# A change to a kernel

A Trainium2 kernel in raw Bass. Each change is traced through the code before it is run; then its result is given, and at the end why.

## The inputs

From the reference program:

~~~python
kernel_name = 'mk_xattn_ffn_d2_seqx_r4_8f49d8'
~~~

The reference program's inputs, by name, type and shape:

~~~text
x: float32 [8, 256, 256]
ctx_768: float32 [8, 256, 192]
mask_BxS_bf1: bool [8, 256]
mask_BxS2_bf1: bool [8, 256]
L0_xattn_Wq: float32 [256, 128]
L0_xattn_Wk: float32 [192, 128]
L0_xattn_Wv: float32 [192, 256]
L0_xattn_W_film_in: float32 [256, 512]
L0_xattn_b_film_in: float32 [512]
L0_xattn_W_film_out: float32 [256, 512]
L0_xattn_b_film_out: float32 [512]
L0_xattn_g_norm_in: float32 [256]
L0_xattn_b_norm_in: float32 [256]
L0_xattn_g_norm_out: float32 [256]
L0_xattn_b_norm_out: float32 [256]
L0_xattn_g_ffn: float32 [256]
L0_xattn_b_ffn: float32 [256]
L0_xattn_W1: float32 [256, 1024]
L0_xattn_b1: float32 [1024]
L0_xattn_W2: float32 [1024, 256]
L0_xattn_b2: float32 [256]
L0_xattn_log_dt: float32 [256]
L0_xattn_A_re: float32 [256, 64]
L0_xattn_A_im: float32 [256, 64]
L0_xattn_C_re: float32 [256, 64]
L0_xattn_C_im: float32 [256, 64]
L0_xattn_D_skip: float32 [256]
L0_xattn_mod_gate: float32 []
L0_ffn_q_nw: float32 [255, 256]
L0_ffn_q_nb: float32 [255]
L0_ffn_q_w1: float32 [256, 256, 16]
L0_ffn_q_b1: float32 [256, 16]
L0_ffn_q_w2: float32 [256, 16, 256]
L0_ffn_q_b2: float32 [256, 256]
L0_ffn_k_nw: float32 [255, 256]
L0_ffn_k_nb: float32 [255]
L0_ffn_k_w1: float32 [256, 256, 16]
L0_ffn_k_b1: float32 [256, 16]
L0_ffn_k_w2: float32 [256, 16, 256]
L0_ffn_k_b2: float32 [256, 256]
L0_ffn_v_nw: float32 [255, 256]
L0_ffn_v_nb: float32 [255]
L0_ffn_v_w1: float32 [256, 256, 16]
L0_ffn_v_b1: float32 [256, 16]
L0_ffn_v_w2: float32 [256, 16, 256]
L0_ffn_v_b2: float32 [256, 256]
L0_ffn_f_nw: float32 [255, 256]
L0_ffn_f_nb: float32 [255]
L0_ffn_f_w1: float32 [256, 256, 16]
L0_ffn_f_b1: float32 [256, 16]
L0_ffn_f_w2: float32 [256, 16, 256]
L0_ffn_f_b2: float32 [256, 256]
L1_xattn_wq: float32 [256, 256]
L1_xattn_bq: float32 [256]
L1_xattn_wk: float32 [192, 256]
L1_xattn_bk: float32 [256]
L1_xattn_wv: float32 [192, 256]
L1_xattn_bv: float32 [256]
L1_xattn_wo: float32 [256, 256]
L1_xattn_bo: float32 [256]
L1_ffn_router_w: float32 [256, 8]
L1_ffn_router_bias: float32 []
L1_ffn_gate_w: float32 [8, 256, 128]
L1_ffn_up_w: float32 [8, 256, 128]
L1_ffn_down_w: float32 [8, 128, 256]
L1_ffn_s_gate_w: float32 [256, 512]
L1_ffn_s_up_w: float32 [256, 512]
L1_ffn_s_down_w: float32 [512, 256]
~~~

## The kernel

This version passes the check below. Parts that the changes do not touch are left out, as marked.

~~~python
from contextlib import ExitStack
import numpy as np
import concourse.bass as bass
from concourse import mybir
ALU = mybir.AluOpType
ACT = mybir.ActivationFunctionType
AX_X = mybir.AxisListType.X
F32 = mybir.dt.float32
BF16 = mybir.dt.bfloat16
I32 = mybir.dt.int32
U8 = mybir.dt.uint8
P = 128
B = 8
S = 256
D = 256
DCTX = 192
CP = DCTX // 2
ST = S // P
DC = D // P
# ... lines 20 to 25 left out
NEG_MASK = -1e30
NEG_TAKEN = -3e38
EPS = 1e-5
NN, NL, LW, DEPTH = 255, 256, 16, 8
H1, DH1 = 16, 16
NE, EI, TOPE = 8, 128, 4
# ... lines 32 to 42 left out
GH = GL * LW
# ... lines 44 to 50 left out
def reached(eng, signal, i, k=None):
    eng.wait_ge(signal.s, i * signal.per + (signal.per if k is None else k))
# ... lines 53 to 73 left out
        self.eng, self.s, self.base, self.per, self.n = eng, handle, turn * per, per, 0
# ... lines 75 to 78 left out
    def wait(self, n=None):
# ... lines 80 to 89 left out
        self.nc, self.ctx, self.dram, self.own = nc, ctx, dram, []
        self.x = self.sb(ctx, "x_tokens", [P, NT, D])
        self.ctxT = self.sb(ctx, "ctx_T", [CP, 2, B * S])
# ... lines 93 to 104 left out
    def sb(self, ctx, name, shape, dt=F32, side="left"):
        return ctx.enter_context(self.nc.sbuf_tensor(name, shape, dt, side=side))
# ... lines 107 to 130 left out
        self.own = []
# ... lines 132 to 141 left out
PARTS = 2 * 32 + 1
BIAS = 5 * D
class FirstWeights:
    LOADS, LATE = 16, 6
    def __init__(self, core, ctx):
        self.dram = core.dram
        def sb(name, shape, dt=F32):
            return core.sb(ctx, "a_" + name, shape, dt)
        wq = sb("wq", [P, DC, P])
        wk = sb("wk", [CP, 2, P])
        wv = sb("wv", [CP, 2, D])
        film = [sb("film_in", [P, DC, 2 * D]), sb("film_out", [P, DC, 2 * D])]
        bias = sb("biases", [PARTS, BIAS])
# ... lines 155 to 165 left out
        self.loaded, self.late = core.lasting_sem("a_loaded"), core.lasting_sem("a_late_loaded")
    def load(self, sp):
        (wq, wk, wv, film, bias, gate, g_in, b_in, g_out, b_out, g_ffn, b_ffn, w1, b1, w2, dft,
         idft, vmask8, tmask8) = self.buffers
        def load(out, in_, signal=self.loaded):
            sp.dma_start(out, in_).then_inc(signal, 16)
        def split(name, p=P):
            return self.dram["L0_xattn_" + name].rearrange("(c p) n -> p c n", p=p)
        def spread(name, n=P):
            return self.dram["L0_xattn_" + name].partition_broadcast(n)
        load(wq[:], split("Wq"))
        load(wk[:], split("Wk", CP))
        load(wv[:], split("Wv", CP))
        load(vmask8[:], self.dram["mask_BxS2_bf1"].rearrange("b s -> (b s)")
             .partition_broadcast(P))
        load(tmask8[:], self.dram["mask_BxS_bf1"])
        load(gate[:], spread("mod_gate"))
        for n, name in enumerate(("b_film_in", "b_film_out")):
            load(bias[:, 2 * D * n:2 * D * (n + 1)], spread(name, PARTS))
        load(bias[:, 4 * D:], spread("b2", PARTS))
        for t, name in ((g_in, "g_norm_in"), (b_in, "b_norm_in"), (g_out, "g_norm_out"),
                        (b_out, "b_norm_out")):
            load(t[:], spread(name))
        for t, name in ((g_ffn, "g_ffn"), (b_ffn, "b_ffn"), (b1, "b1")):
            load(t[:], self.dram["L0_xattn_" + name])
        for n, name in enumerate(("W_film_in", "W_film_out")):
            load(film[n][:], split(name), self.late)
        load(dft[:], self.dram["dft"], self.late)
        load(idft[:], self.dram["idft"], self.late)
        load(w1[:], split("W1"), self.late)
        load(w2[:], split("W2"), self.late)
def first_stage(core, ctx, kr, ki, weights, leaves, tokens):
    nc, dram = core.nc, core.dram
    R = H0 * ST
    HALF = R // 2
    HD = D // 2
    with ExitStack() as own:
        def sb(name, shape, dt=F32):
            return core.sb(own, name, shape, dt)
# ... lines 205 to 208 left out
        loaded, late = weights.loaded, weights.late
        N_LOADS, N_LATE = weights.LOADS, weights.LATE
# ... lines 211 to 233 left out
        neg_mask, half = sb("a_neg_mask", [P, 1]), sb("a_minus_half", [P, ST])
# ... lines 235 to 242 left out
        xnT, qk, score = sb("a_xnT", [P, DC, S]), sb("a_qk", [P, 2, S]), sb("a_score", [P, R, S])
        top = sb("a_top", [P, R, TOPK])
# ... lines 245 to 260 left out
        xT_ps, xT_sb = sig("a_xT_ps"), sig("a_xT_sb")
        proj_ps, proj_sb = sig("a_proj_ps"), sig("a_proj_sb")
        v_ps, v_sb = sig("a_v_ps"), sig("a_v_sb")
# ... lines 264 to 267 left out
        at_ps, at_sb = sig("a_attnT_ps"), sig("a_attnT_sb")
# ... lines 269 to 276 left out
        o_var, o_rs, o_sb, done = sig("a_o_var"), sig("a_o_rstd"), sig("a_o"), sig("a_done")
# ... lines 278 to 281 left out
        scale = float(DH0) ** -0.5
# ... lines 283 to 867 left out
                def values(f, g):
                    at = f * S + g * P
                    for c in range(2):
                        last = pe.matmul(pB[:, g, :], core.ctxT[:, c, at:at + P], wv[:, c, :],
                                         start=(c == 0), stop=(c == 1))
                    return last
# ... lines 874 to 1083 left out
    def __init__(self, core, ctx, name, kinds, tiles=ST, lasting=False):
        self.core, self.kinds, self.tiles = core, kinds, tiles
# ... lines 1086 to 1088 left out
        self.half = core.sb(ctx, name + "_minus_half", [P, tiles])
# ... lines 1090 to 1110 left out
GROUP = 8
# ... lines 1112 to 1114 left out
WORD = 23
WORDS = 2
assert UNITS - 1 <= WORD * WORDS
EXPONENT, FRACTION_BITS = 127, 23
XW = D + 4
# ... lines 1120 to 1158 left out
        do(pool.affine_select(out=self.tri[:], in_=self.tri[:], compare_op=ALU.is_gt, fill=0.0,
                              base=0, pattern=[[1, P]], channel_multiplier=-1))
# ... lines 1161 to 1165 left out
        do(pool.affine_select(out=here, in_=here, compare_op=ALU.is_ge, fill=0.0, base=0,
                              pattern=[[-WORD, WORDS]], channel_multiplier=1))
        do(pool.affine_select(out=here, in_=here, compare_op=ALU.is_ge, fill=0.0, base=WORD - 1,
                              pattern=[[WORD, WORDS]], channel_multiplier=-1))
        n = 0
        for width, step, base, by_row in ((2, P, 0, 1), (4, NL, 0, 0), (NT, P, 0, 1),
                                          (NG8, 1, 0, 0), (NG8, P, 0, 1)):
# ... lines 1173 to 1196 left out
        self.rows = core.dram["group_w"]
# ... lines 1198 to 1202 left out
        at = (f * PAIRS8 + pair) * P
        rows = self.rows[at:at + P]
# ... lines 1205 to 1218 left out
        self.earlier = core.sb(ctx, f"earlier_groups{nf}", [P, nf, NT + 1, NG8], BF16)
# ... lines 1220 to 1223 left out
        self.core, self.tokens, self.leaves = core, tokens, leaves
        self.places, self.rows, self.nw, self.xnT = places, rows, nw, xnT
        def sb(n, shape, dt=F32):
            return core.sb(ctx, "r_" + n, shape, dt)
# ... lines 1228 to 1236 left out
        self.loaded = [core.sem(f"r_loaded{f}") for f in range(self.NF)]
# ... lines 1238 to 1246 left out
        dram = self.core.dram
# ... lines 1248 to 1320 left out
        groups, earlier = self.places.groups, self.places.earlier
        dve.wait_ge(self.G_ps, n + 1)
        at = slice(b * ST, (b + 1) * ST)
# ... lines 1324 to 1376 left out
        self.core, self.leaf_i, self.weights = core, leaf_i, weights
# ... lines 1378 to 1392 left out
        self.core = core
        self.space = core.sb(ctx, "rows_ahead", [P, NT * D])
        self.rows = self.space[:].rearrange("p (b n t d) -> p b n t d", b=self.BATCHES, n=2, t=ST)
# ... lines 1396 to 1410 left out
def group_products(core, name, first, nf, leaves, weights, places, rows, beside, gelu=False,
                   tokens=None, ahead=None):
# ... lines 1413 to 1416 left out
        def sb(n, shape, dt=F32):
            return core.sb(own, f"{name}_{n}", shape, dt)
# ... lines 1419 to 1438 left out
        at = sb("at", [P, NT, NG8])
# ... lines 1440 to 1443 left out
        psY = [core.ps(own, f"{name}_psY{n}", [P, 512]) for n in range(3)]
# ... lines 1445 to 1979 left out
def token_attention(core, leaves, weights, places, rows, leaf_i, ahead):
    nc, dram = core.nc, core.dram
    MASKED, SLOTS4 = 127, 4
    with ExitStack() as own:
        def sb(n, shape, dt=F32):
            return core.sb(own, "t_" + n, shape, dt)
# ... lines 1986 to 1996 left out
        psO, psY = core.ps(own, "t_psO", [P, ST, D]), core.ps(own, "t_psY", [P, DC, S])
        psL, psF = core.ps(own, "t_psL", [P, 2, S]), core.ps(own, "t_psF", [P, 2, S])
        psG = core.ps(own, "t_psG", [P, ST, NG8 + 1])
        loaded, ready = core.sem("t_loaded"), core.sem("t_ready")
# ... lines 2001 to 2019 left out
        with nc.Block() as block:
# ... lines 2021 to 2067 left out
                def weigh(b):
                    act.wait_ge(max_sb, b + 1)
                    for t in range(ST):
                        last = act.activation(p[:, t, :], psS[:, t, :], ACT.Exp,
                                              bias=nmx[:, t:t + 1], scale=float(D) ** -0.5,
                                              accum_out=total[b % 2][:, t:t + 1])
                    last.then_inc(p_sb, 1)
# ... lines 2075 to 2097 left out
            def _(dve):
                def maximum(b):
                    do = Chain(dve, mchain, b, 1)
                    dve.wait_ge(s_ps, b + 1)
                    if b:
                        dve.wait_ge(p_sb, b)
                    do(dve.tensor_reduce(mx[:], psS[:], AX_X, ALU.max))
                    dve.tensor_scalar(nmx[:], mx[:], -float(D) ** -0.5, None, ALU.mult
                                      ).then_inc(max_sb, 1)
                    do.end()
# ... lines 2108 to 2128 left out
                def sides(b):
                    dve.wait_ge(l_ps, b + 1)
                    if b:
                        dve.wait_ge(f_ps, b)
# ... lines 2133 to 2136 left out
                def take(b):
# ... lines 2138 to 2143 left out
                    dve.tensor_copy(rows[:, at, leaf_at(3)], psG[:, :, NG8]).then_inc(g_sb, 1)
# ... lines 2145 to 2151 left out
                dve.memset(places.earlier[:, 0, 0, :], 0.0).then_inc(ready, 1)
                dve.wait_ge(loaded, 16 * 3)
                for c, k in enumerate((P, MASKED)):
                    dve.tensor_scalar(nb[0:k, c:c + 1], nb[0:k, c:c + 1], -1.0, None, ALU.mult
                                      ).then_inc(ready, 1)
                dve.wait_ge(ready, 3)
# ... lines 2158 to 2171 left out
            def _(pe):
# ... lines 2173 to 2196 left out
                def values(b):
                    pe.wait_ge(pT_sb, b + 1)
                    landed(pe, b, 2)
                    if b:
                        pe.wait_ge(y_sb, b)
                    for t in range(ST):
                        for c in range(ST):
                            last = pe.matmul(psO[:, t, :], pT[:, c, t * P:(t + 1) * P],
                                             qkv[b % SLOTS4][:, 2, c, :], start=(c == 0),
                                             stop=(c == ST - 1))
                    last.then_inc(o_ps, 1)
                def turn_y(b):
# ... lines 2209 to 2211 left out
                    transposes(psY, lambda t: rows[:, b * ST + t, 0:D]).then_inc(yT_ps, 1)
# ... lines 2213 to 2221 left out
                def follow(b):
# ... lines 2223 to 2229 left out
                    last.then_inc(f_ps, 1)
# ... lines 2231 to 2239 left out
                for k in range(B + 3):
                    a, b, c, d = k, k - 1, k - 2, k - 3
                    if c == 0:
                        pe.wait_ge(loaded, 16 * 3)
# ... lines 2244 to 2261 left out
QC = H1 // 4
HALVES = 2
SUM_ROW = DH1
def past(eng, signal, count):
# ... lines 2266 to 2280 stand in the diff
        wq, wk, wv, wo, bq, bk, bv, bo = self.buffers
# ... lines 2282 to 2296 stand in the diff
    QK_SLOTS = 3
    with ExitStack() as own:
# ... lines 2299 to 2304 stand in the diff
        v = [sb(f"v{n}", [P, ST, H1, 32]) for n in range(2)]
        top = sb("max", [P, QC, ST, P])
        probT = [sb(f"probT{c}", [P, 4, ST, S]) for c in range(QC)]
        attT = sb("attT", [P, QC, S])
        total = sb("total", [P, HALVES, ST, H1 // 2])
        att, attnT = sb("att", [P, ST, D]), sb("attnT", [P, DC, S])
        norms = Norms(core, own, "c", 1)
        psA = core.ps(own, "c_psA", [P, 4, ST, S])
        psY = [core.ps(own, f"c_psY{n}", [P, 2, S]) for n in range(4)]
        ready, blank = core.sem("c_ready"), core.sem("c_blank")
        ahead_ps, ahead_sb = core.sem("c_first_chunk_ps"), core.sem("c_first_chunk_sb")
        x_in = [core.sem(f"c_x_in{b}") for b in range(B)]
        sig = core.flag
        bias_in, norm, done = (sig("c_" + n) for n in ("bias_in", "norm", "done"))
        raw = [sb(f"raw{n}", [P, 2, ST, S]) for n in range(2)]
        xT_ps, xT_sb, v_ps, v_sb, at_ps, at_sb, f_ps = (
            sig("c_" + n) for n in ("xT_ps", "xT_sb", "v_ps", "v_sb", "at_ps", "at_sb", "f_ps"))
        q_ps, q_sb, k_ps, k_sb, m_ps, m_sb, o_ps, o_sb, t_ps, t_sb = (
            sig("c_" + n, HALVES) for n in ("q_ps", "q_sb", "k_ps", "k_sb", "max_ps", "max_sb",
                                            "o_ps", "o_sb", "t_ps", "t_sb"))
        scores, halved, copied, maxes = (sig("c_" + n, QC) for n in (
# ... lines 2326 to 2336 stand in the diff
                ahead.load(sp)
            @block.gpsimd
            def _(pool):
# ... lines 2340 to 2353 left out
                def front_bias(b):
                    reached(pool, norm, b)
                    pool.tensor_tensor(tiles(b), tiles(b),
                                       bo[:].unsqueeze(1).to_broadcast([P, ST, D]),
                                       ALU.add).then_inc(bias_in.s, 1)
# ... lines 2359 to 2373 stand in the diff
                for b in range(2, B):
                    front(b)
# ... lines 2376 to 2378 left out
                moe_front.root(pool, 0)
            @block.scalar
# ... lines 2381 to 2393 stand in the diff
                    if c >= 2:
                        reached(act, maxes, b, c - 1)
                    elif b:
                        reached(act, maxes, b - 1, c + 3)
                    act.activation(raw[c % 2][:], psA[:, 2:4], ACT.Copy).then_inc(copied.s, 1)
                def weigh(b, c):
                    reached(act, keyed, b, c + 1)
                    act.activation(probT[c][:], psA[:], ACT.Exp, scale=float(DH1) ** -0.5
# ... lines 2402 to 2418 stand in the diff
                queries(0, 0)
                queries(0, 1)
                for b in range(B + 2):
# ... lines 2422 to 2429 stand in the diff
                        weigh(p, 2)
# ... lines 2431 to 2453 stand in the diff
            def _(dve):
                def rows_of(b):
# ... lines 2456 to 2470 left out
                        reached(dve, xT_ps, b - 1)
                    norms.normal(dve, b, 0, xn, rows_of(b)).then_inc(norm.s, 1)
# ... lines 2473 to 2489 stand in the diff
                    dve.tensor_reduce(out[:, 2:4], raw[c % 2][:], AX_X, ALU.max
                                      ).then_inc(maxes.s, 1)
# ... lines 2492 to 2503 stand in the diff
                        o[:, :, :, 0:DH1],
                        total[:, n].unsqueeze(3).to_broadcast([P, ST, H1 // 2, DH1]),
                        ALU.mult).then_inc(t_sb.s, 1)
                    do.end()
                def finish(b):
# ... lines 2509 to 2515 stand in the diff
                dve.wait_ge(blank, 3)
                for t in v:
                    dve.memset(t[:, :, :, SUM_ROW:SUM_ROW + 1], 1.0).then_inc(blank, 1)
# ... lines 2519 to 2521 left out
                dve.wait_ge(loaded, 16 * N_LOADS)
                dve.wait_ge(ready, READY)
# ... lines 2524 to 2526 left out
                for b in range(B + 2):
                    pp, p, n = b - 2, b - 1, b + 1
                    if b == B:
# ... lines 2530 to 2613 stand in the diff
                def score_product(b, c):
                    q, k = qT[b % QK_SLOTS], kT[b % QK_SLOTS]
                    reached(pe, q_sb, b, c // 2 + 1)
                    reached(pe, k_sb, b, c // 2 + 1)
                    if c == 3:
                        reached(pe, exps, b, 1)
                    elif b:
                        reached(pe, exps, b - 1, c + 2)
                    elif c:
# ... lines 2623 to 2645 stand in the diff
                    q, k = qT[b % QK_SLOTS], kT[b % QK_SLOTS]
                    reached(pe, m_sb, b, c // 2 + 1)
                    if c < 2:
                        scores_read(b, c + 3)
                    elif b + 1 < B:
                        scores_read(b + 1, c - 1)
                    else:
# ... lines 2653 to 2659 stand in the diff
                def value_sums(b, n):
# ... lines 2661 to 2690 stand in the diff
                def shares_turned(b):
# ... lines 2692 to 2725 stand in the diff
                x_turned(0)
                query_product(0, 0)
                query_product(0, 1)
                for b in range(B + 2):
# ... lines 2730 to 2778 stand in the diff
NU = NH + NE
class MoeWeights:
    LOADS = 13
    def __init__(self, core, ctx):
        self.dram = core.dram
        def sb(n, shape, dt=F32):
            return core.sb(ctx, "m_" + n, shape, dt)
# ... lines 2786 to 2788 left out
        bias = sb("router_bias", [P, 1])
        lower = sb("lower", [P, NE, NE])
        self.buffers = gate, up, down, router, bias, lower
        self.loaded = core.lasting_sem("m_loaded")
    def load(self, sp):
        gate, up, down, router, bias, lower = self.buffers
        def load(out, in_):
            sp.dma_start(out, in_).then_inc(self.loaded, 16)
        def split(name):
            return self.dram["L1_ffn_" + name].rearrange("(c p) n -> p c n", p=P)
        load(router[:], split("router_w"))
        load(bias[:], self.dram["L1_ffn_router_bias"].partition_broadcast(P))
        load(lower[:].rearrange("p a b -> p (a b)"), self.dram["lower"].partition_broadcast(P))
        for t, name in ((gate, "gate_w"), (up, "up_w")):
            for c in range(DC):
                load(t[:, NH:NU, c, :], self.dram["L1_ffn_" + name][:, c * P:(c + 1) * P, :]
                     .rearrange("e p n -> p e n"))
                load(t[:, 0:NH, c, :], self.dram["L1_ffn_s_" + name][c * P:(c + 1) * P, :]
                     .rearrange("p (u n) -> p u n", n=P))
        load(down[:, NH:NU, :], self.dram["L1_ffn_down_w"].rearrange("e p n -> p e n"))
        load(down[:, 0:NH, :], split("s_down_w"))
class MoeFront:
    def __init__(self, core, ctx):
        def flag(n):
            return Signal(core.lasting_sem("m_" + n))
        self.core = core
        self.xn = core.sb(ctx, "m_xn", [P, MT, D])
        self.xnT = core.sb(ctx, "m_xnT", [P, DC, MS])
        self.norms = Norms(core, ctx, "m", 1, MT, lasting=True)
        self.norm, self.t_ps, self.t_sb = (flag(n) for n in ("norm", "t_ps", "t_sb"))
        self.ready, self.nchain, self.pchain = (core.lasting_sem("m_" + n) for n in (
# ... lines 2820 to 2829 left out
    def set_half(self, pool):
        pool.memset(self.norms.half[:], -0.5).then_inc(self.ready, 1)
        pool.wait_ge(self.ready, 1)
# ... lines 2833 to 2836 left out
    def chunk_turned(self, pe, out, c):
        for t in range(MT):
            last = pe.transpose(out[:, t * P:(t + 1) * P], self.xn[:, t, c * P:(c + 1) * P],
                                self.core.ident[:])
        return last
def moe(core, weights, front):
    nc, dram = core.nc, core.dram
    TURNS = B * S // MS
    with ExitStack() as own:
        def sb(n, shape, dt=F32):
            return core.sb(own, "m_" + n, shape, dt)
        gate, up, down, router, bias, lower = weights.buffers
        loaded, N_LOADS = weights.loaded, weights.LOADS
        xnT = front.xnT
        top = sb("max", [P, MT])
# ... lines 2852 to 2862 left out
        norm, t_ps, t_sb = front.norm, front.t_ps, front.t_sb
        r_ps, cen, exps, weights, shared, out_sb = (
            sig("m_" + n) for n in ("r_ps", "centred", "exps", "weights", "shared", "out_sb"))
# ... lines 2866 to 2871 left out
        with nc.Block() as block:
# ... lines 2873 to 2883 left out
            def _(act):
                def transposed(b):
                    reached(act, t_ps, b)
                    released(act, g_ps, b)
                    act.activation(xnT[:].rearrange("p c s -> p (c s)"),
                                   psX[:].rearrange("p t d -> p (t d)"), ACT.Copy
                                   ).then_inc(t_sb.s, 1)
# ... lines 2891 to 2905 left out
            def _(dve):
# ... lines 2907 to 2913 left out
                def router_weights(do, i):
# ... lines 2915 to 2936 left out
                    dve.tensor_tensor(wt[:], wt[:], total[:].unsqueeze(2).to_broadcast(e8),
                                      ALU.mult).then_inc(weights.s, 1)
# ... lines 2939 to 2978 left out
                dve.wait_ge(loaded, 16 * N_LOADS)
                in_turns(dve, step, TURNS)
            @block.tensor
            def _(pe):
# ... lines 2983 to 3032 left out
                pe.wait_ge(loaded, 16 * N_LOADS)
                in_turns(pe, step, TURNS)
def program(nc, dram):
    with ExitStack() as ctx:
        core = Core(nc, ctx, dram)
        leaf_i = core.sb(ctx, "leaf_rows", [P, NT, 4], I32)
        with ExitStack() as tables:
            leaves = Leaves(core, tables)
            tokens = TokenFactors(core, tables)
            with ExitStack() as first:
                kr = core.sb(first, "kernel_re", [P, 2, D])
                ki = core.sb(first, "kernel_im", [P, 2, D])
                weights = FirstWeights(core, first)
                core.phase(first_stage, first, kr, ki, weights, leaves, tokens)
            with ExitStack() as ffn:
                weights = GroupWeights(core, ffn)
                rows = core.sb(ffn, "token_rows", [P, NT, XW])
# ... lines 3050 to 3065 left out
def _layout(inputs):
# ... lines 3067 to 3084 left out
    def columns(v):
        return np.ascontiguousarray(v.reshape(-1, P).T)
    for n in ("L0_xattn_g_ffn", "L0_xattn_b_ffn", "L0_xattn_b1", "mask_BxS_bf1"):
        a[n] = columns(a[n])
    def padded(w):
        out = np.zeros((w.shape[0], H1, 32), w.dtype)
# ... lines 3091 to 3098 stand in the diff
    for n in ("L0_xattn_mod_gate", "L1_ffn_router_bias"):
        a[n] = a[n].reshape(1)
    return a
def _tables():
# ... lines 3103 to 3110 left out
    leaf_units = np.repeat(np.eye(GL), LW, axis=1)
    tri = np.triu(np.ones((P, P)), 1)
# ... lines 3113 to 3120 stand in the diff
    from concourse.bass_utils import run_bass_kernel_spmd as _run
    nc = _bacc.Bacc("TRN2", target_bir_lowering=False, num_devices=1)
    arrays = _layout(inputs)
    arrays.update({k: np.ascontiguousarray(v, dtype=np.float32) for k, v in _tables().items()})
    dram = {}
# ... lines 3126 to 3128 left out
        dram[name] = nc.dram_tensor(f"in_{name}", a.shape, _mybir.dt.from_np(a.dtype),
                                    kind="ExternalInput").ap()
# ... lines 3131 to 3134 left out
~~~

## The check

Each version is built for the chip and then run in the instruction-level simulator with its race detector on. The run must end, and the outputs must be finite and agree with the reference within bounds. A version can fail by a data race, a semaphore race, a deadlock, NaN or inf, wrong values, a read of memory that it has not written, or a refusal by the build. The simulator fills memory that was never written with NaN and refuses most reads of bytes that still belong to an earlier tile.

## Change 1, to the kernel above

~~~diff
--- before.py
+++ after.py
@@ -2266,15 +2266,16 @@
     if count > 0:
         eng.wait_ge(signal.s, count)
 class SecondWeights:
-    LOADS = 7 + H1
+    LOADS = 8 + H1
     def __init__(self, core, ctx):
         self.dram = core.dram
         def sb(n, shape):
             return core.sb(ctx, "c_" + n, shape, side="right")
-        wq, wk = sb("wq", [P, DC, QC * P]), sb("wk", [CP, 2, QC * P])
+        wq, wk = sb("wq", [P, DC, D]), sb("wk", [CP, 2, D])
         wv, wo = sb("wv", [CP, 2, D]), sb("wo", [P, DC, D])
         bq, bk = sb("bq", [P, QC]), sb("bk", [P, QC])
         bv, bo = sb("bv", [P, D]), sb("bo", [P, D])
+        self.own = sb("own_rows", [P, 2])
         self.buffers = wq, wk, wv, wo, bq, bk, bv, bo
         self.loaded = core.lasting_sem("c_loaded")
     def load(self, sp):
@@ -2282,15 +2283,16 @@
         dram = self.dram
         def load(out, in_):
             sp.dma_start(out, in_).then_inc(self.loaded, 16)
-        load(wq[:], dram["c_wq"].rearrange("(c p) n -> p c n", p=P))
-        load(wk[:], dram["c_wk"].rearrange("(c p) n -> p c n", p=CP))
+        load(wq[:], dram["L1_xattn_wq"].rearrange("(c p) n -> p c n", p=P))
+        load(wk[:], dram["L1_xattn_wk"].rearrange("(c p) n -> p c n", p=CP))
         load(wv[:], dram["L1_xattn_wv"].rearrange("(c p) n -> p c n", p=CP))
         load(bq[:], dram["c_bq"])
         load(bk[:], dram["c_bk"])
+        load(self.own[:], dram["own_rows"])
         load(bv[:], dram["L1_xattn_bv"].partition_broadcast(P))
         load(bo[:], dram["L1_xattn_bo"].partition_broadcast(P))
         for h in range(H1):
-            r = h % 8 * DH1
+            r = (4 * (h % 2) + h % 8 // 2) * DH1
             load(wo[r:r + DH1, h // 8, :], dram["c_wo"][32 * h:32 * h + DH1, :])
 def second_attention(core, weights, last, ahead, moe_front):
     nc, dram = core.nc, core.dram
@@ -2299,6 +2301,7 @@
         def sb(n, shape, dt=F32):
             return core.sb(own, "c_" + n, shape, dt)
         wq, wk, wv, wo, bq, bk, bv, bo = weights.buffers
+        own_rows = weights.own
         loaded, N_LOADS = weights.loaded, weights.LOADS
         xn, xnT = sb("xn", [P, ST, D]), sb("xnT", [P, DC, S])
         qT, kT = ([sb(f"{w}{n}", [P, QC, S]) for n in range(QK_SLOTS)] for w in ("qT", "kT"))
@@ -2326,11 +2329,15 @@
             "scores", "halved", "copied", "maxes"))
         keyed, exps = sig("c_keyed", QC), sig("c_exps", QC)
         nchain, dchain, pchain = (core.sem("c_" + n) for n in ("dve_norm", "dve", "pool"))
-        READY = 1 + 4
-        KEYS_AT, QUERIES_AT = (2, 2), (2, 3)
-        SHIFTS_AT, SUMS_AT, TURNED_AT = (0, 1), (0, 3), (3, 0)
-        def keys_at(b, n):
-            return psY[0] if (b, n) == (0, 1) else psY[KEYS_AT[n]]
+        READY = 1 + 8
+        SUM_AT = (SUM_ROW, 0)
+        VALUES, KEYS = psY[0], psY[3]
+        def turns(b):
+            return psY[1 + b % 2]
+        def beside(b):
+            return psY[2 - b % 2]
+        def head_at(c, r):
+            return 8 * (c // 2) + 2 * r + c % 2
         with nc.Block() as block:
             @block.sync
             def _(sp):
@@ -2359,15 +2366,16 @@
                 pool.memset(norms.half[:], -0.5).then_inc(ready, 1)
                 pool.wait_ge(last.added, 16 * NT)
                 front(0)
-                pool.wait_ge(ready, 1)
+                pool.wait_ge(loaded, 16 * N_LOADS)
+                for j in range(8):
+                    pool.wait_ge(ready, 1 + j)
+                    pool.affine_select(out=bk[:, j % 2::2], in_=bk[:, j % 2::2],
+                                       compare_op=ALU.not_equal, fill=-1.0,
+                                       base=-(32 * (j // 2) + SUM_AT[j % 2]),
+                                       pattern=[[0, QC // 2]], channel_multiplier=1
+                                       ).then_inc(ready, 1)
                 front_root(0)
                 front(1)
-                pool.wait_ge(loaded, 16 * N_LOADS)
-                for j in range(4):
-                    pool.wait_ge(ready, 1 + j)
-                    pool.affine_select(out=bk[:], in_=bk[:], compare_op=ALU.not_equal, fill=-1.0,
-                                       base=-(32 * j + SUM_ROW), pattern=[[0, QC]],
-                                       channel_multiplier=1).then_inc(ready, 1)
                 front_bias(0)
                 front_root(1)
                 front_bias(1)
@@ -2381,13 +2389,14 @@
             def _(act):
                 def turned_x(b):
                     reached(act, xT_ps, b)
-                    act.activation(xnT[:], psY[1][:], ACT.Copy).then_inc(xT_sb.s, 1)
+                    act.activation(xnT[:], (beside(b - 1) if b else turns(0))[:], ACT.Copy
+                                   ).then_inc(xT_sb.s, 1)
                 def queries(b, n):
                     reached(act, q_ps, b, n + 1)
-                    for c in range(2):
-                        last = act.activation(qT[b % QK_SLOTS][:, 2 * n + c, :],
-                                              psY[QUERIES_AT[n]][:, c, :], ACT.Identity,
-                                              bias=bq[:, 2 * n + c:2 * n + c + 1])
+                    for c in (2 * n, 2 * n + 1):
+                        last = act.activation(qT[b % QK_SLOTS][:, c, :], turns(b)[:, n, :],
+                                              ACT.Identity, bias=bq[:, c:c + 1],
+                                              scale=own_rows[:, c % 2:c % 2 + 1])
                     last.then_inc(q_sb.s, 1)
                 def copy(b, c):
                     reached(act, scores, b, c + 1)
@@ -2402,17 +2411,18 @@
                                    ).then_inc(exps.s, 1)
                 def heads(b, n):
                     reached(act, o_ps, b, n + 1)
-                    act.activation(attT[:, 2 * n:2 * n + 2, :], psY[SUMS_AT[n]][:], ACT.Copy
+                    act.activation(attT[:, 2 * n:2 * n + 2, :], turns(b + 1)[:], ACT.Copy
                                    ).then_inc(o_sb.s, 1)
                 def turned_back(b):
                     reached(act, at_ps, b)
-                    act.activation(attnT[:], psY[1][:], ACT.Copy).then_inc(at_sb.s, 1)
+                    act.activation(attnT[:], beside(b + 2)[:], ACT.Copy).then_inc(at_sb.s, 1)
                 def moe_turned():
                     act.wait_ge(ahead_ps, 1)
-                    act.activation(moe_front.xnT[:, 0, :], psY[2][:].rearrange("p a s -> p (a s)"),
+                    act.activation(moe_front.xnT[:, 0, :], KEYS[:].rearrange("p a s -> p (a s)"),
                                    ACT.Copy).then_inc(ahead_sb, 1)
                     reached(act, moe_front.t_ps, 0)
-                    act.activation(moe_front.xnT[:, 1, :], psY[1][:].rearrange("p a s -> p (a s)"),
+                    act.activation(moe_front.xnT[:, 1, :],
+                                   beside(B)[:].rearrange("p a s -> p (a s)"),
                                    ACT.Copy).then_inc(moe_front.t_sb.s, 1)
                 act.wait_ge(loaded, 16 * N_LOADS)
                 turned_x(0)
@@ -2422,8 +2432,8 @@
                     pp, p, n = b - 2, b - 1, b + 1
                     if b < B:
                         copy(b, 0)
-                    if 0 <= p < B:
-                        heads(p, 0)
+                    if 0 < b < B:
+                        queries(b, 1)
                     if 0 <= pp < B:
                         turned_back(pp)
                     if 0 <= p < B:
@@ -2431,23 +2441,22 @@
                     if b < B:
                         copy(b, 1)
                     if 0 <= p < B:
+                        heads(p, 0)
+                    if n < B:
+                        turned_x(n)
+                    if 0 <= p < B:
                         weigh(p, 3)
                     if b < B:
                         copy(b, 2)
-                    if 0 <= p < B:
-                        if p == B - 1:
-                            moe_turned()
-                        heads(p, 1)
-                    if n < B:
-                        turned_x(n)
-                    if b < B:
-                        weigh(b, 0)
                     if n < B:
                         queries(n, 0)
                     if b < B:
+                        weigh(b, 0)
                         copy(b, 3)
-                    if n < B:
-                        queries(n, 1)
+                    if p == B - 1:
+                        moe_turned()
+                    if 0 <= p < B:
+                        heads(p, 1)
                     if b < B:
                         weigh(b, 1)
             @block.vector
@@ -2473,17 +2482,19 @@
                 def values(b):
                     reached(dve, v_ps, b)
                     heads_of = [t.rearrange("p t (h d) -> p t h d", h=H1) for t in (
-                        psY[1][:], bv[:].unsqueeze(1).to_broadcast([P, ST, D]))]
+                        VALUES[:], bv[:].unsqueeze(1).to_broadcast([P, ST, D]))]
                     dve.tensor_tensor(v[b % 2][:, :, :, 0:DH1], *heads_of, ALU.add
                                       ).then_inc(v_sb.s, 1)
                 def keys(b, n):
                     reached(dve, k_ps, b, n + 1)
-                    dve.tensor_tensor(kT[b % QK_SLOTS][:, 2 * n:2 * n + 2, :], keys_at(b, n)[:],
-                                      bk[:, 2 * n:2 * n + 2].unsqueeze(2).to_broadcast([P, 2, S]),
-                                      ALU.add).then_inc(k_sb.s, 1)
+                    for c in (2 * n, 2 * n + 1):
+                        last = dve.tensor_scalar(kT[b % QK_SLOTS][:, c, :], KEYS[:, n, :],
+                                                 own_rows[:, c % 2:c % 2 + 1], bk[:, c:c + 1],
+                                                 ALU.mult, ALU.add)
+                    last.then_inc(k_sb.s, 1)
                 def maximum(b, c):
                     reached(dve, scores, b, c + 1)
-                    out = top[:, c].rearrange("p t (r k) -> p r t k", k=32)[:, :, :, SUM_ROW]
+                    out = top[:, c].rearrange("p t (r k) -> p r t k", k=32)[:, :, :, SUM_AT[c % 2]]
                     dve.tensor_reduce(out[:, 0:2], psA[:, 0:2], AX_X, ALU.max
                                       ).then_inc(halved.s, 1)
                     reached(dve, copied, b, c + 1)
@@ -2492,12 +2503,12 @@
                 def shift_rows(b, n):
                     reached(dve, m_ps, b, n + 1)
                     rows = qT[b % QK_SLOTS][:, 2 * n:2 * n + 2, :]
-                    dve.tensor_tensor(rows, psY[SHIFTS_AT[n]][:], rows, ALU.add
+                    dve.tensor_tensor(rows, (turns(b) if n else KEYS)[:], rows, ALU.add
                                       ).then_inc(m_sb.s, 1)
                 def divided(b, n):
                     do = Chain(dve, dchain, HALVES * b + n, 1)
                     reached(dve, t_ps, b, n + 1)
-                    o = psY[TURNED_AT[n]][:].rearrange("p t (h d) -> p t h d", d=32)
+                    o = (VALUES if n else turns(b + 1))[:].rearrange("p t (h d) -> p t h d", d=32)
                     do(dve.reciprocal(total[:, n], o[:, :, :, SUM_ROW]))
                     dve.tensor_tensor(
                         att[:, :, n * P:(n + 1) * P].rearrange("p t (h d) -> p t h d", d=DH1),
@@ -2509,7 +2520,7 @@
                     reached(dve, f_ps, b)
                     reached(dve, bias_in, b)
                     x_i = core.x[:, b * ST:(b + 1) * ST, :]
-                    dve.tensor_tensor(x_i, psY[2][:], x_i, ALU.add).then_inc(done.s, 1)
+                    dve.tensor_tensor(x_i, VALUES[:], x_i, ALU.add).then_inc(done.s, 1)
                 for t in v:
                     dve.memset(t[:], 0.0).then_inc(blank, 1)
                 dve.memset(top[:], 0.0).then_inc(blank, 1)
@@ -2530,84 +2541,72 @@
                         moe_front.statistics(dve, 0)
                     if b < B:
                         maximum(b, 0)
+                    if 0 < b < B:
+                        keys(b, 1)
                     if n < B:
                         normalise(n)
-                    if 0 <= pp < B:
-                        finish(pp)
                     if b == B:
                         moe_front.normalise(dve, 0)
                     if b < B:
                         maximum(b, 1)
+                        values(b)
+                        shift_rows(b, 0)
                     if 0 <= p < B:
                         divided(p, 0)
                     if b < B:
-                        values(b)
-                        shift_rows(b, 0)
+                        maximum(b, 2)
                     if n < B:
                         keys(n, 0)
-                    if b < B:
-                        maximum(b, 2)
                     if n + 1 < B:
                         statistics(n + 1)
                     if b < B:
                         maximum(b, 3)
+                    if 0 <= pp < B:
+                        finish(pp)
+                    if b < B:
+                        shift_rows(b, 1)
                     if 0 <= p < B:
                         divided(p, 1)
-                    if b < B:
-                        shift_rows(b, 1)
-                    if n < B:
-                        keys(n, 1)
             @block.tensor
             def _(pe):
                 def x_turned(b):
                     reached(pe, norm, b)
-                    if b:
-                        reached(pe, v_sb, b - 1)
+                    if b > 2:
+                        reached(pe, at_sb, b - 3)
+                    elif b == 2:
+                        reached(pe, m_sb, 0, 2)
+                    out = beside(b - 1) if b else turns(0)
                     for t in range(ST):
                         for c in range(DC):
-                            last = pe.transpose(psY[1][:, c, t * P:(t + 1) * P],
+                            last = pe.transpose(out[:, c, t * P:(t + 1) * P],
                                                 xn[:, t, c * P:(c + 1) * P], core.ident[:])
                     last.then_inc(xT_ps.s, 1)
-                def value_product(b):
-                    if b > 1:
-                        reached(pe, at_sb, b - 2)
-                    elif b:
-                        reached(pe, m_sb, 0, 2)
-                    else:
-                        reached(pe, xT_sb, 0)
-                    for g in range(ST):
-                        for k in range(2):
-                            at = b * S + g * P
-                            last = pe.matmul(psY[1][:, g, :], core.ctxT[:, k, at:at + P],
-                                             wv[:, k, :], start=(k == 0), stop=(k == 1))
-                    last.then_inc(v_ps.s, 1)
+                def value_product(b, g):
+                    if b and g == 0:
+                        reached(pe, t_sb, b - 1, 2)
+                    for k in range(2):
+                        at = b * S + g * P
+                        last = pe.matmul(VALUES[:, g, :], core.ctxT[:, k, at:at + P],
+                                         wv[:, k, :], start=(k == 0), stop=(k == 1))
+                    if g == ST - 1:
+                        last.then_inc(v_ps.s, 1)
                 def head_product(out, w, src, n, signal):
-                    for c in range(2):
-                        at = (2 * n + c) * P
-                        for k in range(2):
-                            last = pe.matmul(out[:, c, :], w[:, k, at:at + P], src(k),
-                                             start=(k == 0), stop=(k == 1))
+                    for k in range(2):
+                        last = pe.matmul(out[:, n, :], w[:, k, n * P:(n + 1) * P], src(k),
+                                         start=(k == 0), stop=(k == 1))
                     last.then_inc(signal.s, 1)
                 def query_product(b, n):
-                    reached(pe, xT_sb, b)
                     if n == 0:
-                        reached(pe, k_sb, b, 1)
-                    elif b > 1:
-                        reached(pe, o_sb, b - 2, 2)
+                        reached(pe, xT_sb, b)
                     elif b:
-                        reached(pe, q_sb, 0, 2)
-                    head_product(psY[QUERIES_AT[n]], wq, lambda k: xnT[:, k, :], n, q_ps)
+                        reached(pe, q_sb, b, 1)
+                    head_product(turns(b), wq, lambda k: xnT[:, k, :], n, q_ps)
                 def key_product(b, n):
                     if n and b:
-                        reached(pe, q_sb, b, 1)
-                    elif b > 2:
-                        reached(pe, done, b - 3)
-                    elif b == 2:
-                        reached(pe, k_sb, 1, 2)
+                        reached(pe, k_sb, b, 1)
                     elif b:
-                        reached(pe, q_sb, 0, 1)
-                    head_product(keys_at(b, n), wk, lambda k: core.ctxT[:, k, b * S:(b + 1) * S], n,
-                                 k_ps)
+                        reached(pe, m_sb, b - 1, 1)
+                    head_product(KEYS, wk, lambda k: core.ctxT[:, k, b * S:(b + 1) * S], n, k_ps)
                 def scores_read(b, count):
                     reached(pe, halved, b, count)
                     reached(pe, copied, b, count)
@@ -2623,23 +2622,21 @@
                         scores_read(0, c)
                     for t in range(ST):
                         for r in range(4):
-                            rows = slice(32 * r, 32 * r + DH1)
+                            rows = slice(32 * r, 32 * r + (32 if c % 2 else DH1))
                             last = pe.matmul(psA[:, r, t, :], q[rows, c, t * P:(t + 1) * P],
                                              k[rows, c, :], start=True, stop=True)
                     last.then_inc(scores.s, 1)
                 def shift_turned(b, n):
                     reached(pe, maxes, b, 2 * (n + 1))
-                    if n and b + 1 < B:
-                        reached(pe, xT_sb, b + 1)
-                    elif n:
-                        reached(pe, v_sb, b)
+                    if n == 0:
+                        reached(pe, k_sb, b, 2)
                     elif b:
-                        reached(pe, o_sb, b - 1, 1)
+                        reached(pe, o_sb, b - 1, 2)
                     else:
-                        reached(pe, k_sb, 0, 2)
+                        reached(pe, q_sb, 0, 2)
                     for c in range(2):
                         for t in range(ST):
-                            last = pe.transpose(psY[SHIFTS_AT[n]][:, c, t * P:(t + 1) * P],
+                            last = pe.transpose((turns(b) if n else KEYS)[:, c, t * P:(t + 1) * P],
                                                 top[:, 2 * n + c, t, :], core.ident[:])
                     last.then_inc(m_ps.s, 1)
                 def keyed_product(b, c):
@@ -2653,7 +2650,7 @@
                         reached(pe, exps, b, c)
                     for g in range(ST):
                         for r in range(4):
-                            rows = slice(32 * r, 32 * r + SUM_ROW + 1)
+                            rows = slice(32 * r, 32 * r + (32 if c % 2 else SUM_ROW + 1))
                             last = pe.matmul(psA[:, r, g, :], k[rows, c, g * P:(g + 1) * P],
                                              q[rows, c, :], start=True, stop=True)
                     last.then_inc(keyed.s, 1)
@@ -2661,30 +2658,29 @@
                     reached(pe, v_sb, b)
                     if n:
                         reached(pe, t_sb, b, 1)
-                    elif b:
-                        reached(pe, t_sb, b - 1, 2)
+                    elif b + 1 < B:
+                        reached(pe, q_sb, b + 1, 2)
                     else:
-                        reached(pe, m_sb, 0, 1)
+                        reached(pe, at_sb, b - 2)
                     for c in range(2):
                         reached(pe, exps, b, 2 * n + c + 1)
                         for g in range(ST):
                             for r in range(4):
-                                last = pe.matmul(psY[SUMS_AT[n]][32 * r:32 * r + 32, c, :],
-                                                 v[b % 2][:, g, 4 * (2 * n + c) + r, :],
+                                last = pe.matmul(turns(b + 1)[32 * r:32 * r + 32, c, :],
+                                                 v[b % 2][:, g, head_at(2 * n + c, r), :],
                                                  probT[2 * n + c][:, r, g, :],
                                                  start=(g == 0), stop=(g == ST - 1))
                     last.then_inc(o_ps.s, 1)
                 def heads_turned(b, n):
                     reached(pe, o_sb, b, n + 1)
-                    if n and b + 1 < B:
-                        reached(pe, m_sb, b + 1, 1)
-                    elif n == 0 and b + 1 < B:
-                        reached(pe, q_sb, b + 1, 2)
-                    elif n == 0:
-                        reached(pe, o_sb, b - 1, 2)
+                    if n and b:
+                        reached(pe, done, b - 1)
+                    elif n:
+                        reached(pe, v_sb, 1)
+                    out = VALUES if n else turns(b + 1)
                     for t in range(ST):
                         for c in range(2):
-                            last = pe.transpose(psY[TURNED_AT[n]][:, t, c * P:(c + 1) * P],
+                            last = pe.transpose(out[:, t, c * P:(c + 1) * P],
                                                 attT[:, 2 * n + c, t * P:(t + 1) * P],
                                                 core.ident[:])
                     last.then_inc(t_ps.s, 1)
@@ -2692,34 +2688,29 @@
                     reached(pe, t_sb, b)
                     if b + 1 < B:
                         reached(pe, m_sb, b + 1, 2)
-                    else:
-                        reached(pe, moe_front.t_sb, 0)
                     for t in range(ST):
                         for c in range(DC):
-                            last = pe.transpose(psY[1][:, c, t * P:(t + 1) * P],
+                            last = pe.transpose(beside(b + 2)[:, c, t * P:(t + 1) * P],
                                                 att[:, t, c * P:(c + 1) * P], core.ident[:])
                     last.then_inc(at_ps.s, 1)
                 def moe_turn():
                     reached(pe, moe_front.norm, 0)
-                    reached(pe, done, B - 2)
-                    moe_front.chunk_turned(pe, psY[2][:].rearrange("p a s -> p (a s)"), 0
+                    reached(pe, m_sb, B - 1, 1)
+                    moe_front.chunk_turned(pe, KEYS[:].rearrange("p a s -> p (a s)"), 0
                                            ).then_inc(ahead_ps, 1)
                     reached(pe, at_sb, B - 2)
-                    moe_front.chunk_turned(pe, psY[1][:].rearrange("p a s -> p (a s)"), 1
+                    moe_front.chunk_turned(pe, beside(B)[:].rearrange("p a s -> p (a s)"), 1
                                            ).then_inc(moe_front.t_ps.s, 1)
-                def output_product(b):
-                    reached(pe, at_sb, b)
-                    if b + 2 < B:
-                        reached(pe, k_sb, b + 2, 2)
-                    elif b + 1 < B:
-                        reached(pe, done, b - 1)
-                    else:
-                        pe.wait_ge(ahead_sb, 1)
-                    for t in range(ST):
-                        for c in range(DC):
-                            last = pe.matmul(psY[2][:, t, :], attnT[:, c, t * P:(t + 1) * P],
-                                             wo[:, c, :], start=(c == 0), stop=(c == DC - 1))
-                    last.then_inc(f_ps.s, 1)
+                def output_product(b, t):
+                    if t == 0:
+                        reached(pe, at_sb, b)
+                        if b + 2 < B:
+                            reached(pe, v_sb, b + 2)
+                    for c in range(DC):
+                        last = pe.matmul(VALUES[:, t, :], attnT[:, c, t * P:(t + 1) * P],
+                                         wo[:, c, :], start=(c == 0), stop=(c == DC - 1))
+                    if t == ST - 1:
+                        last.then_inc(f_ps.s, 1)
                 pe.wait_ge(loaded, 16 * N_LOADS)
                 key_product(0, 0)
                 key_product(0, 1)
@@ -2730,49 +2721,50 @@
                     pp, p, n = b - 2, b - 1, b + 1
                     if b < B:
                         score_product(b, 0)
-                    if 0 <= p < B:
-                        value_sums(p, 0)
+                        value_product(b, 0)
                     if 0 <= pp < B:
                         shares_turned(pp)
                     if 0 <= p < B:
                         keyed_product(p, 2)
-                    if 0 <= pp < B:
-                        output_product(pp)
+                        value_sums(p, 0)
                     if b < B:
                         score_product(b, 1)
+                        value_product(b, 1)
+                    if n < B:
+                        x_turned(n)
+                    if 0 <= p < B:
+                        keyed_product(p, 3)
+                    if b < B:
+                        shift_turned(b, 0)
                     if 0 <= p < B:
                         heads_turned(p, 0)
-                    if b < B:
-                        value_product(b)
-                    if 0 <= p < B:
-                        keyed_product(p, 3)
                     if b == B:
                         moe_turn()
+                    if n < B:
+                        query_product(n, 0)
                     if b < B:
-                        shift_turned(b, 0)
+                        score_product(b, 2)
+                    if 0 <= pp < B:
+                        output_product(pp, 0)
                     if n < B:
                         key_product(n, 0)
                     if b < B:
-                        score_product(b, 2)
+                        keyed_product(b, 0)
                     if 0 <= p < B:
                         value_sums(p, 1)
-                    if n < B:
-                        x_turned(n)
-                    if b < B:
-                        keyed_product(b, 0)
-                    if n < B:
-                        query_product(n, 0)
                     if b < B:
                         score_product(b, 3)
+                    if 0 <= pp < B:
+                        output_product(pp, 1)
+                    if n < B:
+                        key_product(n, 1)
+                    if b < B:
+                        keyed_product(b, 1)
+                        shift_turned(b, 1)
                     if 0 <= p < B:
                         heads_turned(p, 1)
                     if n < B:
                         query_product(n, 1)
-                    if b < B:
-                        keyed_product(b, 1)
-                        shift_turned(b, 1)
-                    if n < B:
-                        key_product(n, 1)
 MT = 4
 MS = MT * P
 NH = SI // P
@@ -3091,8 +3083,11 @@
         out[:, :, 0:DH1] = w.reshape(-1, H1, DH1)
         return out.reshape(-1, H1 * 32)
     for n in "qk":
-        a["c_w" + n] = padded(a.pop("L1_xattn_w" + n))
-        a["c_b" + n] = columns(padded(a.pop("L1_xattn_b" + n)[None, :]))
+        heads = a.pop("L1_xattn_b" + n).reshape(2, 4, 2, DH1)
+        spread = np.zeros((2, 2, 4, 2, DH1), heads.dtype)
+        for half in range(2):
+            spread[:, half, :, half] = heads[:, :, half]
+        a["c_b" + n] = columns(spread)
     a["c_wo"] = np.ascontiguousarray(padded(a.pop("L1_xattn_wo").T).T)
     for n in ("mask_BxS_bf1", "mask_BxS2_bf1"):
         a[n] = a[n].view(np.uint8)
@@ -3113,8 +3108,9 @@
     counts = np.concatenate([P * np.arange(NT), np.arange(TILES),
                              np.tril(np.ones((NG, NG)), -1).ravel()])
     lower = np.tril(np.ones((NE, NE)), -1).ravel()
+    own_rows = np.stack([np.arange(P) // DH1 % 2 == half for half in range(2)], 1)
     return {"dft": dft, "idft": idft, "kernel_dft": kd, "leaf_units": leaf_units, "tri": tri,
-            "counts": counts, "lower": lower}
+            "counts": counts, "lower": lower, "own_rows": own_rows}
 def kernel(**inputs):
     import concourse.bacc as _bacc
     from concourse import mybir as _mybir
~~~

### Trace

1. The diff, in order:
- `SecondWeights`: `wq`, `wk` shrink to D columns, `own_rows` [P, 2] is added, LOADS becomes 8 + H1, and the `wo` rows are permuted.
- Constants: `READY = 1 + 8`, `SUM_AT`, `VALUES` = psY[0], `KEYS` = psY[3], `turns`, `beside`, `head_at`.
- Pool: eight `affine_select` on `bk`, placed before `front_root(0)`.
- ACT: new banks, a masked query scale, new order of steps.
- DVE: masked keys, shift column by parity, new banks and order.
- PE: value and output products are split by half, and the key halves, like the query halves, now share one bank; new waits (among them `t_sb`, `k_sb`, `q_sb`, `m_sb`, `at_sb`, `v_sb`, `done`) and order.
- `_layout`: biases are spread by half. `_tables`: `own_rows`.

2. Loads. wq, wk, wv, bq, bk, own, bv and bo are 8, plus 16 loads for `wo`. LOADS = 24 agrees. `own_rows` is returned by `_tables`, cast to float32 and made a DRAM input. The boolean is `p // 16 % 2 == half`, so column 0 keeps rows 0..15 of each 32 and column 1 keeps rows 16..31.

3. Are heads consistent? Block n of `wq` holds heads 8n..8n+7 in rows of 16. In chunk c = 2n+half, row group r holds head 8n+2r+half, and `head_at(c, r)` gives the same. The bias `spread[:, half, :, half]` has shape (2, 4, 16), equal to `heads[:, :, half]`; reshaped to (4, 128) and transposed, its column is 2n+half. In `att`, after `heads_turned`, chunk c and group r land at slot 4*(c%2)+r. The `wo` row `(4 * (h % 2) + h % 8 // 2) * DH1` is that slot. These agree.

4. Shift rows. An even chunk uses row 16 and an odd one row 0. `bk[:, j % 2::2]` has 2 columns and pattern `[[0, QC // 2]]` has 2. For j = 0..7 the base names rows 0, 32, 64, 96 plus 16 or 0. `kT` there is 0·x + (-1). `qT` there is 0 until `shift_rows` adds the maximum. Does `score_product` for odd c, which reads 32 rows, see the shift? `shift_rows(b, n)` needs `m_ps`, which needs `maxes`, which needs `scores` for both chunks, so the product reads 0 there. Closed by `reached(pe, maxes, b, 2 * (n + 1))`.

5. Pool. The memset brings `ready` to 1. Select j waits 1 + j and increments, giving 9 at the end = READY. The first select waits for 1, so the removed `pool.wait_ge(ready, 1)` is covered before `front_root(0)`. `bk` is read by the selects after the full `loaded` count. The `scale` and bias operands on ACT are [P, 1] SBUF slices, which the Trainium skill's ScalarE page allows.

6. Banks. Each psY is 2·256·4 = 2048 bytes, one bank. `turns(0)` = psY[1] and `turns(1)` = psY[2]. `beside(b - 1)` equals `turns(b)`, and `beside(b + 2)` equals `turns(b + 1)`. So x, queries and late shifts of b use `turns(b)`, while head sums, their first transposes and shares of b use `turns(b + 1)`. ACT and DVE name the same banks as PE.

7. Prologue on one bank. `query_product(0, 1)` has n = 1 and b = 0, so neither branch waits. It writes `turns(0)[:, 1, :]` right behind `query_product(0, 0)`, whose `q_ps` lets ACT read `turns(0)[:, 0, :]`. The bytes are disjoint but the bank is one. `key_product(0, 1)` against `keys(0, 0)` in `KEYS` has the same form. Is anything printed ordering them? PE issues both products with only `loaded` before the keys and `xT_sb` before query half 0. The Trainium skill's PSUM page says that TensorE and another engine in one bank × quadrant at once collide, even on disjoint columns. For b > 0 the waits `q_sb, b, 1` and `k_sb, b, 1` exclude it; for b = 0 it remains possible, depending on timing. This stays open.

8. `VALUES` in iteration 0. PE runs `score_product(0, 0)`, then `value_product(0, 0)` with no wait, later `value_product(0, 1)`, which increments `v_ps` to 1. Two groups at disjoint columns, each finished before the next starts, keep their data: a start clears bits, not data. DVE `values(0)` reads after `v_ps`. Iteration 0 has p = -1, so no `heads_turned` and no `divided`; `t_sb` stays 0.

9. PE in iteration 1 (p = 0). First is `score_product(1, 0)`, then `value_product(1, 0)`. Its guard is `if b and g == 0: reached(pe, t_sb, b - 1, 2)`. `reached` computes i·per + k, and `t_sb` is made with `HALVES`, per = 2. The wait is `t_sb >= 0·2 + 2 = 2`. Who has incremented by then? The only increments come from `divided`, `ALU.mult).then_inc(t_sb.s, 1)`, once per half.

10. `divided(0, 0)` runs in DVE iteration 1 behind `reached(dve, t_ps, 0, 1)`, so `t_ps >= 1`. `t_ps` is incremented only by `heads_turned`. PE calls `heads_turned(p, 0)` with p = b - 1, thus `heads_turned(0, 0)` in iteration 1, after `shift_turned(1, 0)`. `heads_turned(0, 1)` is called near the end of iteration 1. Both stand behind `value_product(1, 0)` on PE's own queue.

11. Could another path bring `t_sb` to 2? `moe_front.t_sb` is made from "m_t_sb", a different semaphore. Iteration 0 calls nothing with p = 0. So PE waits for 2 increments that need two later PE instructions. `value_product(1, 0)` never starts, DVE stops at or before `t_ps >= 1`, and ACT stops at or before `heads(0, 0)`, which needs `o_ps` from `value_sums(0, 0)`, also behind the wait. In general at iteration b the bank's previous reader issued earlier is `divided(b - 2, 1)`, while the wait names `b - 1`. The cycle holds on every schedule.

12. Is the neighbouring wait of the same kind? `heads_turned(b, 1)` waits `done, b - 1`. It runs in iteration b+1, where both halves of `output_product(b - 1, ·)` are issued earlier and `finish(b - 1)` precedes `divided(b, 1)` on DVE: satisfiable. `value_sums(b, 0)` waits `q_sb, b + 1, 2`, from ACT `queries(b + 1, 1)` early in iteration b+1, whose product ended iteration b: satisfiable. `output_product(b, 0)` waits `v_sb, b + 2`, from `values(b + 2)` in the same iteration, after both `value_product` halves: satisfiable. `shift_turned(b, 0)` waits `k_sb, b, 2`, from `keys(b, 1)` early in iteration b: satisfiable.

13. Weighing. The layout, masks and counts agree. Two faults remain: the possible same-bank meeting in the prologue (step 7), which a detector might report earlier but which needs overlap in time, and the wait at `value_product(1, 0)`, which closes a cycle through PE's own order whatever the timing. The certain one ranks first. The forecast is a deadlock at iteration 1, with PE waiting on `c_t_sb >= 2`, at value 0.

Verdict before the run: it deadlocks (chance of passing: 2 in 100).

### Result

The version failed with a data race.

~~~text
PsumBankConflict: PSUM bank conflict (core 0): DVE READ(c_psY3) and the earlier PE WRITE(c_psY3) both use PSUM bank 7, partitions 0-31, and nothing orders them: the earlier instruction is PE instruction #2564 and engine DVE is only synchronized with PE instructions through #2562.
Prior Instruction I-25597 :  PE Matmult out=[dt.float32@c_psY3_set+256:[[512, 128], [1, 256]]] in=[dt.float32@ctx_T_set+2048:[[4096, 96], [1, 256]], dt.float32@c_wk_set+384:[[512, 96], [1, 128]]] start_tensor_calc=False stop_tensor_calc=True tile_size=(128, 128) tile_position=(0, 0)  update:S[c_k_ps]++1
Current Instruction I-25177 : DVE TensorScalarPtr wait:S[c_k_ps]>=1 out=[dt.float32@c_kT0_set:[[1024, 128], [1, 256]]] in=[dt.float32@c_psY3_set:[[512, 128], [1, 256]], dt.float32@c_own_rows_set:[[2, 128], [1, 1]], dt.float32@c_bk_set:[[4, 128], [1, 1]]] op0=AluOpType.mult reverse0=False op1=AluOpType.add reverse1=False apply_transpose=False is_tensor_scalar_addr=False is_scalar_tensor_tensor=False is_tensor_tensor_scan=False negate_second_output=False 
~~~

## Trying a fix

Step 7: PE #2564 is `key_product(0, 1)`, writing PSUM bank 7 (`c_psY3`, `KEYS`); `keys(0, 0)` on DVE is ordered only through #2562. Both half-1 products need half 0's read awaited at b = 0. Also `value_product` must name b - 2 (steps 9 to 11).

~~~diff
--- before.py
+++ after.py
@@ -2583,6 +2583,8 @@
                     last.then_inc(xT_ps.s, 1)
                 def value_product(b, g):
-                    if b and g == 0:
-                        reached(pe, t_sb, b - 1, 2)
+                    if b > 1 and g == 0:
+                        reached(pe, t_sb, b - 2, 2)
+                    elif b and g == 0:
+                        reached(pe, v_sb, 0)
                     for k in range(2):
                         at = b * S + g * P
@@ -2599,9 +2601,9 @@
                     if n == 0:
                         reached(pe, xT_sb, b)
-                    elif b:
+                    else:
                         reached(pe, q_sb, b, 1)
                     head_product(turns(b), wq, lambda k: xnT[:, k, :], n, q_ps)
                 def key_product(b, n):
-                    if n and b:
+                    if n:
                         reached(pe, k_sb, b, 1)
                     elif b:
~~~

Half 1 of the first keys and queries now waits for DVE or ACT to have read half 0. `VALUES` is reused after `values(0)` at b = 1, and after `divided(b - 2, 1)` later, both issued an iteration earlier, so no cycle remains there. The new risk is the left-out DVE prologue: `keys(0, 0)` must likely not stand behind something from `x_turned(0)`. The other bank waits, traced through all iterations, appear to close. Chance of passing: 86 in 100.

The patched version passed the check.

The pass confirms the patched version as a whole; it was not run on a chip. The patch cures the fault by ordering half 0's read before half 1's write. It gives up half 1's product beside half 0's read in batch 0, the overlap that nothing ruled out before. "Both half-1 products need" is too narrow: `keys` and `queries` could wait for both products. No run tested the `q_sb` or `value_product` hunk alone.

## Why change 1 failed

The Trainium skill's PSUM page gives the rule: two engines have to be kept apart per bank and quadrant, not per byte. Before the change the halves of batch 0 lay in different banks: `keys_at` gave psY[2] and psY[0], and `QUERIES_AT` gave psY[2] and psY[3].

The result on a chip could be wrong: the page measures such an overlap as `PSUM_COLLISION`, status 1004, with wrong data for the reader. Whether the two overlap here was not run.

The trace in hindsight. Step 7 found both conflicts, then left them "open" as depending on timing. Step 13 ranked the later cycle first because it closes "whatever the timing". Unchecked was the checker's rule: it asks whether anything orders the pair, not whether they overlap. The call of `keys(0, 0)` is not printed, but the main loop calls `keys` only for batches from 1 on, so it likely comes before the loop, whereas the stuck wait lies in iteration 1. The race is then met first.

The cycle of steps 9 to 11 follows from the code. The failing run stopped with the race, so it did not show the cycle. The patched version lacks it: it waits `t_sb` of `b - 2`, and `v_sb` of batch 0 for `b = 1`.

To carry over. When a change splits a product over the halves of one PSUM bank, check that the first half's reader is ordered against the second half's write, the first trip included where the `if b` guards fall away. An unordered pair that the run meets first is reported before a certain deadlock further on.
